# A change to a kernel

A Trainium2 kernel in raw Bass. Each change is traced through the code before it is run; then its result is given, and at the end why.

## The inputs

From the reference program:

~~~python
kernel_name = 'mk_macaron_d1_jaxref_r4_bfeb35'
_drawn_inputs = setup_inputs
def setup_inputs(seed: int=0):
    np.random.seed(seed)
    _w = jnp.asarray
    def _L0_attn_setup():
        import jax, jax.numpy as jnp
        import numpy as np
        B, S, D = (4, 1024, 256)
        H = 16
        HD = D // H
        def feature_map(x):
            return jnp.exp(-jnp.square(x) * 0.5)
        key = jax.random.key(seed)
        ks = jax.random.split(key, 9)
        s = 1.0 / np.sqrt(D)
        return {'x': jax.random.normal(ks[0], (B, S, D), dtype=jnp.float32), 'Wq': jax.random.normal(ks[1], (D, D), dtype=jnp.float32) * s, 'bq': jax.random.normal(ks[2], (D,), dtype=jnp.float32) * s, 'Wk': jax.random.normal(ks[3], (D, D), dtype=jnp.float32) * s, 'bk': jax.random.normal(ks[4], (D,), dtype=jnp.float32) * s, 'Wv': jax.random.normal(ks[5], (D, D), dtype=jnp.float32) * s, 'bv': jax.random.normal(ks[6], (D,), dtype=jnp.float32) * s, 'Wo': jax.random.normal(ks[7], (D, D), dtype=jnp.float32) * s, 'bo': jax.random.normal(ks[8], (D,), dtype=jnp.float32) * s}
    _L0_attn_in = _L0_attn_setup()
    def _L0_ffn_setup():
        import jax, jax.numpy as jnp
        import numpy as np
        CAPACITY_FACTOR = 1.25
        key = jax.random.key(seed)
        k1, k2, k3, k4 = jax.random.split(key, 4)
        B, T, D, F, E = (4, 1024, 256, 1024, 8)
        s = 0.02
        return {'x': jax.random.normal(k1, (B, T, D), dtype=jnp.float32), 'wg': jax.random.normal(k2, (D, E), dtype=jnp.float32) * s, 'W1': jax.random.normal(k3, (E, D, F), dtype=jnp.float32) * s, 'b1': jnp.zeros((E, F), dtype=jnp.float32), 'W2': jax.random.normal(k4, (E, F, D), dtype=jnp.float32) * s, 'b2': jnp.zeros((E, D), dtype=jnp.float32)}
    _L0_ffn_in = _L0_ffn_setup()
    _d = {'L0_attn_x': _L0_attn_in['x'], 'L0_attn_Wq': _L0_attn_in['Wq'], 'L0_attn_bq': _L0_attn_in['bq'], 'L0_attn_Wk': _L0_attn_in['Wk'], 'L0_attn_bk': _L0_attn_in['bk'], 'L0_attn_Wv': _L0_attn_in['Wv'], 'L0_attn_bv': _L0_attn_in['bv'], 'L0_attn_Wo': _L0_attn_in['Wo'], 'L0_attn_bo': _L0_attn_in['bo'], 'L0_ffn_wg': _L0_ffn_in['wg'], 'L0_ffn_W1': _L0_ffn_in['W1'], 'L0_ffn_b1': _L0_ffn_in['b1'], 'L0_ffn_W2': _L0_ffn_in['W2'], 'L0_ffn_b2': _L0_ffn_in['b2']}
    _x0 = _d['L0_attn_x']
    _d['L0_attn_x'] = jax.random.normal(jax.random.fold_in(jax.random.key(seed), 1), (8, 512, 256), dtype=_x0.dtype)
    del _x0
    return _d
def setup_inputs(seed=0):
    import zlib
    import numpy as np
    out = dict(_drawn_inputs(seed))
    spreads = {'L0_ffn_b1': (0.0, 0.8), 'L0_ffn_b2': (0.0, 0.776)}
    factors = {'L0_attn_bq': 5.461,
     'L0_attn_bk': 5.699,
     'L0_attn_bo': 7.665,
     'L0_ffn_wg': 3.876,
     'L0_ffn_W1': 5.173,
     'L0_ffn_W2': 4.786}
    for name, (base, spread) in spreads.items():
        noise = np.random.default_rng([zlib.crc32(name.encode()), seed]).standard_normal(out[name].shape)
        drawn = base * np.exp(spread * noise) if base else spread * noise
        out[name] = jnp.asarray(drawn.astype(out[name].dtype))
    for name, factor in factors.items():
        out[name] = (out[name] * factor).astype(out[name].dtype)
    return out
~~~

## The kernel

This version passes the check below. Parts that the changes do not touch are left out, as marked.

~~~python
from contextlib import ExitStack
import concourse.bass as bass
from concourse import mybir
F32 = mybir.dt.float32
F32R = mybir.dt.float32r
BF16 = mybir.dt.bfloat16
I32 = mybir.dt.int32
U32 = mybir.dt.uint32
ALU = mybir.AluOpType
ACT = mybir.ActivationFunctionType
AX = mybir.AxisListType
P = 128
N, D, E, F = 4096, 256, 8, 1024
HD = 16
KD, FB = D // P, F // P
T = N // P
TC = 4
C = T // TC
CW = TC * P
CAP = int(N / E * 1.25) + 1
SL = CAP + CAP % 2
ST = -(-SL // P)
TAIL = SL - (ST - 1) * P
GA = 3
GROUPS = ((0, GA * P, 0, GA), (GA * P, SL, GA, ST))
HW = GROUPS[0][1]
MEAN, RSTD, WGT, TOK, ROW = D, D + 1, D + 2, D + 3, D + 4
# ... lines 28 to 36 stand in the diff
            return ctx.enter_context(nc.sbuf_tensor(name, shape, dt))
        def sem(name):
            return ctx.enter_context(nc.semaphore(name))
        slots = nc.dram_tensor("slots", (E * SL, ROW), F32, kind="Internal").ap()
        x1 = nc.dram_tensor("x1", (N, D), F32, kind="Internal").ap()
        bank = [ctx.enter_context(nc.psum_tensor(f"bank{i}", [P, 512], F32)) for i in range(8)]
        xe = sb("xe", [P, T, ROW])
        raw1, raw2 = sb("raw1", [P, KD * F]), sb("raw2", [P, FB * D])
        w1h, w1l = sb("w1h", [P, 2, KD * F], F32R), sb("w1l", [P, 2, KD * F], F32R)
        w2h, w2l = sb("w2h", [P, 2, FB * D], F32R), sb("w2l", [P, 2, FB * D], F32R)
        hi_part, lo_part = sb("hi_part", [P, FB * SL], F32R), sb("lo_part", [P, FB * SL], F32R)
        zth, ztl = sb("zth", [P, KD, SL], F32R), sb("ztl", [P, KD, SL], F32R)
# ... lines 49 to 55 stand in the diff
        first_code = sb("first_code", [P, E])
        code_i = sb("code_i", [P, E], I32)
        slot_pos = sb("slot_pos", [P, ST])
        pos_i = sb("pos_i", [P, ST], I32)
        tok_i = sb("tok_i", [P, T], I32)
        zero_row = sb("zero_row", [P, ROW])
        nbias = sb("nbias", [P, 2, TC])
        stats = sb("stats", [P, 2, TC, 6])
        dlt, code, ranks = (sb(n, [P, TC, E]) for n in ("dlt", "code", "ranks"))
        hot = sb("hot", [P, TC, E], BF16)
        col = sb("col", [P, 8, TC])
        base = sb("base", [P, E])
# ... lines 68 to 73 stand in the diff
            room[t.name] = a + n
            return t[:, a:a + n]
        arena = sb("arena", [P, 7 * KD * CW])
        za, zr = (cut(arena, TC * D).rearrange("p (t d) -> p t d", t=TC) for _ in range(2))
# ... lines 78 to 85 left out
        xs = lend(2 * ST, ROW).rearrange("p (b t) c -> p b t c", b=2)
        hbuf, zs, b2s, ro, xb = lend(NH, HW), lend(GA, D), lend(2, D), lend(NRO, D), lend(2, D)
# ... lines 88 to 93 left out
        hh = hi_part[:].rearrange("p (f n) -> p f n", f=FB)
        hl = lo_part[:].rearrange("p (f n) -> p f n", f=FB)
# ... lines 96 to 98 left out
        s_x = [sem(f"s_x{c}") for c in range(C)]
        s_small = sem("s_small")
        s_wa = sem("s_wa")
        s_shape = sem("s_shape")
        s_const = sem("s_const")
        s_conv = sem("s_conv")
        s_zero = sem("s_zero")
        s_init = sem("s_init")
        s_wah, s_wal = sem("s_wah"), sem("s_wal")
        r_st, r_ag, r_ve, r_rs, r_nb, r_z = (sem(f"r_{n}") for n in ("st", "ag", "ve", "rs", "nb", "z"))
        a_st, a_ag, a_ve, a_rs, a_z = (sem(f"a_{n}") for n in ("st", "ag", "ve", "rs", "z"))
        r_t, r_tc, r_lg = sem("r_t"), sem("r_tc"), sem("r_lg")
        rt_pick, rt_slot, rt_exp, rt_cnt, rt_used = (
            sem(f"rt_{n}") for n in ("pick", "slot", "exp", "cnt", "used"))
        s_disp = sem("s_disp")
        a_t, a_zh, a_zl, a_bo = sem("a_t"), sem("a_zh"), sem("a_zl"), sem("a_bo")
        a_qkv, a_ev, a_pair, a_exp = (sem(f"a_{n}") for n in ("qkv", "ev", "pair", "exp"))
        a_cf, a_o, a_oh, a_ol, a_y, a_x2 = (sem(f"a_{n}") for n in ("cf", "o", "oh", "ol", "y", "x2"))
# ... lines 117 to 123 stand in the diff
        e_out = [sem(f"e_out{i}") for i in range(NRO)]
        x_rows = x.rearrange("(p t) d -> p t d", p=P)
        x1_rows = x1.rearrange("(p t) d -> p t d", p=P)
        out_rows = out.rearrange("(p t) d -> p t d", p=P)
# ... lines 128 to 133 stand in the diff
            def tiles(c):
                return slice(TC * c, TC * c + TC)
# ... lines 136 to 207 stand in the diff
            g_.memset(upto_f[:], 1.0)
            g_.memset(head_f[:], 1.0)
            g_.memset(half[:], -0.5)
            g_.memset(base[:], 0.0)
            g_.iota(tok_i[:], pattern=[[1, T]], base=0, channel_multiplier=T)
            g_.iota(pos_i[:], pattern=[[P, ST]], base=0, channel_multiplier=1)
            g_.iota(code_i[:], pattern=[[-1, E]], base=E, channel_multiplier=0).then_inc(s_shape, 1)
            pool.wait_ge(s_shape, 1)
            g_.affine_select(out=ident[:], in_=ident[:], compare_op=ALU.not_equal, fill=1.0, base=0,
# ... lines 217 to 223 left out
            g_.affine_select(out=blk, in_=blk, compare_op=ALU.is_ge, fill=0.0, base=HD - 1,
                             pattern=[[HD, P // HD], [0, HD]], channel_multiplier=-1).then_inc(s_const, 1)
            def rstd(ve, rs, c, n):
                pool.wait_ge(ve, n + 1)
                v = xe[:, TC * c:TC * c + TC, RSTD]
                g_.tensor_tensor(v, v, half[:], ALU.pow).then_inc(rs, 1)
            def dispatch(c, n):
                pool.wait_ge(rt_slot, SLOT * (n + 1))
                if n == 0:
                    pool.wait_ge(s_zero, 16)
                for t in range(TC * c, TC * c + TC):
# ... lines 235 to 252 stand in the diff
                if c >= 2:
                    dispatch(c - 2, c - 2)
            results(0)
            def add_bo(c):
                pool.wait_ge(a_z, c + 1)
                for t in range(TC * c, TC * c + TC):
                    i = g_.tensor_tensor(xe[:, t, 0:D], xe[:, t, 0:D], bos[:], ALU.add)
                i.then_inc(a_bo, 1)
            def pair(c, m):
                pool.wait_ge(a_ev, 6 * c + 2 * m + 2)
                g_.tensor_tensor(sqq[:, m, :], sqq[:, m, :], sqk[:, m, :], ALU.add).then_inc(a_pair, 1)
# ... lines 264 to 280 left out
        def _(act):
            s_ = nc.scalar
            def router_copy(c, ffn):
                n = C * ffn + c
                for k in range(KD):
                    act.wait_ge(r_t, KD * n + k + 1)
                    after(act, r_lg, n)
                    s_.copy(zrt[:, k, :], bank[k][:]).then_inc(r_tc, 1)
            def router_exp(n):
                act.wait_ge(rt_pick, PICK * n + 3)
                s_.activation(dlt[:], dlt[:], ACT.Exp).then_inc(rt_exp, 1)
            def router_norm(c, n):
                act.wait_ge(r_nb, n + 1)
                after(act, r_t, KD * n)
                for i in range(TC):
                    t = TC * c + i
# ... lines 297 to 334 stand in the diff
                if c >= 1:
                    router_exp(c - 1)
# ... lines 337 to 376 stand in the diff
                        act.wait_ge(a_t, KD * c + k + 1)
                        after(act, a_qkv, 6 * (c - 1))
                        s_.copy(zh[c % 2][:, k, :], bank[k][:]).then_inc(a_zh, 1)
                def o_hi(c, m):
                    act.wait_ge(a_o, KD * c + m + 1)
                    after(act, a_y, 2 * c)
                    s_.copy(oh[:, m, :], ob[:, m, :]).then_inc(a_oh, 1)
                def squares(c, m):
                    for i, (sq, which) in enumerate(((sqq, 0), (sqk, 1))):
# ... lines 386 to 388 left out
                        s_.activation(sq[:, m, :], bank[2 + u % 3][:], ACT.Square,
                                      bias=bqs[:, which, m:m + 1]).then_inc(a_ev, 1)
                def head_exp(c, m):
                    act.wait_ge(a_pair, KD * c + m + 1)
                    s_.activation(sqq[:, m, :], sqq[:, m, :], ACT.Exp, scale=-0.5).then_inc(a_exp, 1)
                def values(c):
                    for m in range(KD):
# ... lines 396 to 398 left out
                        s_.activation(vb[:, m, :], bank[2 + u % 3][:], ACT.Identity,
                                      bias=bqs[:, 2, m:m + 1]).then_inc(a_ev, 1)
# ... lines 401 to 422 left out
        def _(dve):
            v_ = nc.vector
            pieces = lambda a: a.rearrange("p k m d -> p (k m d)")
            def tile_stats(c, n, st, par, i):
                v_.bn_stats(stats[:, par, i, :], xe[:, TC * c + i, 0:D]).then_inc(st, 1)
            def ln_moments(c, n, st, ag, ve, par):
# ... lines 429 to 433 left out
                v_.tensor_scalar(v, v, EPS, None, ALU.add).then_inc(ve, 1)
            def router_bias(c, n):
                dve.wait_ge(r_rs, n + 1)
                v_.scalar_tensor_tensor(out=nbias[:, n % 2, :], in0=xe[:, TC * c:TC * c + TC, MEAN], scalar=-1.0,
                                        in1=xe[:, TC * c:TC * c + TC, RSTD], op0=ALU.mult,
                                        op1=ALU.mult).then_inc(r_nb, 1)
# ... lines 440 to 470 left out
            def slot(c, n, i):
# ... lines 472 to 488 left out
                elif i == 6:
                    dve.wait_ge(rt_slot, SLOT * n + 6)
                    q = v_.tensor_scalar(col[:, 6, :], col[:, 5, :], float(CAP), FAR, ALU.is_gt, ALU.mult)
                elif i == 7:
                    q = v_.tensor_tensor(col[:, 7, :], col[:, 5, :], col[:, 4, :], ALU.add)
                elif i == 8:
                    dve.wait_ge(rt_slot, SLOT * n + 8)
                    q = v_.tensor_tensor(slot_i[:, tiles], col[:, 7, :], col[:, 6, :], ALU.add)
                elif i == 9:
                    q = v_.tensor_copy(xe[:, tiles, TOK], tok_i[:, tiles])
                q.then_inc(rt_slot, 1)
            def route_end(ffn):
# ... lines 501 to 569 stand in the diff
            v_.tensor_copy(first_code[:], code_i[:]).then_inc(s_conv, 1)
            dve.wait_ge(s_conv, 1)
            for s in range(-1, C + 2):
                new, old = 0 <= s + 1 < C, 0 <= s - 1 < C
# ... lines 574 to 583 left out
                if new:
                    router_bias(s + 1, s + 1)
                if old:
# ... lines 587 to 637 stand in the diff
                v_.tensor_tensor(w1l[:, 1, :], raw1[:], w1h[:, 1, :].bitcast(F32), ALU.subtract).then_inc(s_wal, 1)
                def z_lo(c):
                    for m in range(KD):
                        dve.wait_ge(a_zh, KD * c + m + 1)
                        v_.tensor_tensor(zl[c % 2][:, m, :], bank[m][:], zh[c % 2][:, m, :].bitcast(F32),
                                         ALU.subtract).then_inc(a_zl, 1)
                def weigh(c, m):
                    dve.wait_ge(a_cf, KD * c + m + 1)
                    dve.wait_ge(a_ev, 6 * c + 5 + m)
                    after(dve, a_ol, KD * (c - 1) + m + 1)
                    after(dve, a_oh, KD * (c - 1) + m + 1)
                    v_.tensor_tensor(ob[:, m, :], bank[5][:], vb[:, m, :], ALU.mult).then_inc(a_o, 1)
# ... lines 650 to 653 left out
                def add_y(c, h):
                    dve.wait_ge(a_bo, c + 1)
                    h += 2 * c
                    dve.wait_ge(a_y, h + 1)
                    xt = xe[:, 2 * h:2 * h + 2, 0:D]
                    v_.tensor_tensor(xt, bank[6][:].rearrange("p (t d) -> p t d", t=2), xt,
                                     ALU.add).then_inc(a_x2, 1)
# ... lines 661 to 714 left out
        def _(pe):
# ... lines 716 to 734 left out
            def counts(n):
                pe.wait_ge(rt_pick, PICK * n + 5)
                after(pe, rt_slot, SLOT * n)
                h = hot[:].rearrange("p t e -> p (t e)")
                w = TC * E
                t_.matmul(bank[5][:, 0:w], upto[:], h, start=True, stop=False)
                for i in range(1, TC):
                    t_.matmul(bank[5][:, E * i:w], ones[:], h[:, 0:w - E * i], start=False, stop=(i == TC - 1))
# ... lines 743 to 787 stand in the diff
                    after(pe, r_tc, KD * s)
                    turn(s, s, zr, r_z, r_t)
                if s >= 1:
                    counts(s - 1)
# ... lines 792 to 822 stand in the diff
                    which, m = ((0, 0), (1, 0), (0, 1), (1, 1), (2, 0), (2, 1))[i]
                    u = 6 * c + i
                    pe.wait_ge(a_zl, KD * (c + 1))
                    pe.wait_ge(s_wal, 1)
                    after(pe, a_ev, u - 2)
                    ms = slice(m * P, (m + 1) * P)
                    for k in range(KD):
                        q = three(bank[2 + u % 3][:], wah[:, k, which, ms], wal[:, k, which, ms],
                                  zh[c % 2][:, k, :], zl[c % 2][:, k, :], k == 0, k == KD - 1)
                    q.then_inc(a_qkv, 1)
                def coeff(c, m):
# ... lines 834 to 837 left out
                    t_.matmul(bank[5][:], head_f[:], sqq[:, m, :], start=True, stop=True).then_inc(a_cf, 1)
                def project(c, h):
# ... lines 840 to 846 left out
                    q.then_inc(a_y, 1)
# ... lines 848 to 876 left out
def kernel(L0_attn_x, L0_attn_Wq, L0_attn_bq, L0_attn_Wk, L0_attn_bk, L0_attn_Wv, L0_attn_bv, L0_attn_Wo,
           L0_attn_bo, L0_ffn_wg, L0_ffn_W1, L0_ffn_b1, L0_ffn_W2, L0_ffn_b2):
    import numpy as np
    import concourse.bacc as bacc
# ... lines 881 to 892 stand in the diff
        "bo": a(np.asarray(L0_attn_bo).reshape(1, D)),
        "wg": a(np.asarray(L0_ffn_wg).reshape(KD, P, E).transpose(1, 0, 2)),
    }
# ... lines 896 to 898 left out
    out = nc.dram_tensor("out", (N, D), F32, kind="ExternalOutput").ap()
    macaron(nc, *args, out)
    r = run_bass_kernel_spmd(nc, [arrays], core_ids=[0])
    return a(r.results[0]["out"].reshape(P, T, D).transpose(1, 0, 2)).reshape(_OUT)
~~~

## The check

Each version is built for the chip and then run in the instruction-level simulator with its race detector on. The run must end, and the outputs must be finite and agree with the reference within bounds. A version can fail by a data race, a semaphore race, a deadlock, NaN or inf, wrong values, a read of memory that it has not written, or a refusal by the build. The simulator fills memory that was never written with NaN and refuses most reads of bytes that still belong to an earlier tile. The race detector takes semaphore waits and drains, with what follows from them, as order. Queue order serves between TensorE's matmuls and transposes, except in the row-tile case below; on another engine it does not order a compute instruction's write after an earlier compute instruction's read, whatever the distance. It also counts as data races, when nothing orders them, two engines on one PSUM bank and 32-partition quadrant, reads included; two matmuls from different row tiles of one tiling mode into one bank and quadrant; and two Pool instructions in which different Q7 cores both read or both write the same 16 partitions, the cores being counted from each operand's start partition. A wait on an engine's compute instruction covers its earlier compute instructions. Most reads of SBUF or PSUM bytes last written under another tensor's name are refused, padding included.

## Change 1, to the kernel above

~~~diff
--- before.py
+++ after.py
@@ -28,9 +28,24 @@
 EPS = 1e-5
 FAR = 1.0e6
 NH, NRO, NY = 4, 3, ST
+SURE = ST - 2
 ZP = 48
 PICK, SLOT = 7, 10
 HU = 2 * FB
+EC = 2
+class Turn:
+    def __init__(self, ffn, i, b):
+        self.b = b
+        self.e = 2 * i + b
+        self.n = i + E // 2 * ffn
+        self.g = self.n * 2 + b + EC
+def turns(ffn, engine):
+    with engine.Fori(0, E // 2 - 1) as i:
+        yield Turn(ffn, i, 0), Turn(ffn, i, 1), False
+        yield Turn(ffn, i, 1), Turn(ffn, i + 1, 0), False
+    i = E // 2 - 1
+    yield Turn(ffn, i, 0), Turn(ffn, i, 1), False
+    yield Turn(ffn, i, 1), Turn(ffn + 1, 0, 0), True
 def macaron(nc, x, w12, b1, b2, wa, bqkv, bo, wg, out):
     with ExitStack() as ctx:
         def sb(name, shape, dt=F32):
@@ -49,7 +64,7 @@
         ident, upto_f, ones_f, head_f = (sb(n, [P, P]) for n in ("ident", "upto_f", "ones_f", "head_f"))
         upto, ones = sb("upto", [P, P], BF16), sb("ones", [P, P], BF16)
         wgs = sb("wgs", [P, KD, E])
-        b1s = sb("b1s", [P, E * FB])
+        b1s = sb("b1s", [P, 2, FB])
         bqs = sb("bqs", [P, 3, KD])
         bos = sb("bos", [P, D])
         half = sb("half", [P, TC])
@@ -68,6 +83,7 @@
         unused = sb("unused", [P, E, ST])
         slot_i = sb("slot_i", [P, T], U32)
         tok_idx = sb("tok_idx", [P, 2, ST], U32)
+        filled = sb("filled", [P, E], I32)
         room = {}
         def cut(t, n):
             a = room.get(t.name, 0)
@@ -117,7 +133,7 @@
         s_x2st = sem("s_x2st")
         e_raw1, e_raw2 = sem("e_raw1"), sem("e_raw2")
         e_w1h, e_w1l, e_w2h, e_w2l = sem("e_w1h"), sem("e_w1l"), sem("e_w2h"), sem("e_w2l")
-        e_xs, e_b2 = [sem("e_xs0"), sem("e_xs1")], [sem("e_b20"), sem("e_b21")]
+        e_xs, e_b1, e_b2 = ([sem(f"e_{n}0"), sem(f"e_{n}1")] for n in ("xs", "b1", "b2"))
         e_z, e_tz, e_zh, e_zl = (sem(f"e_{n}") for n in ("z", "tz", "zh", "zl"))
         e_l1, e_g, e_hh, e_hl = sem("e_l1"), sem("e_g"), sem("e_hh"), sem("e_hl")
         e_y, e_xb, e_ro, e_idx = sem("e_y"), sem("e_xb"), sem("e_ro"), sem("e_idx")
@@ -128,6 +144,9 @@
         def after(e, s, n):
             if n > 0:
                 e.wait_ge(s, n)
+        def credit(e, *sems):
+            for s, n in sems:
+                e.sem_inc(s, EC * n)
         block = ctx.enter_context(nc.Block())
         @block.sync
         def _(sp):
@@ -136,72 +155,67 @@
             for c in range(C):
                 sp.dma_start(xe[:, tiles(c), 0:D], x_rows[:, tiles(c)]).then_inc(s_x[c], 16)
                 if c == 0:
-                    for dst, src in ((wgs, wg), (b1s, b1), (bqs, bqkv)):
+                    for dst, src in ((wgs, wg), (bqs, bqkv)):
                         sp.dma_start(dst[:], src).then_inc(s_small, 16)
                     sp.dma_start(bos[:], bo.partition_broadcast(P)[:, 0, :]).then_inc(s_small, 16)
                 if c == 1:
                     sp.wait_ge(s_const, 1)
                     sp.dma_start(slots.rearrange("(p a) c -> p a c", p=ZP),
                                  zero_row[0:ZP, None, :].broadcast_to([ZP, E * SL // ZP, ROW])).then_inc(s_zero, 16)
-            def weights1(g):
-                if g == E + 1:
-                    sp.wait_ge(s_wal, 1)
-                after(sp, e_w1l, KD * g)
-                sp.dma_start(raw1[:], w12[g % E, :, 0:KD * F]).then_inc(e_raw1, 16)
-            def weights2(g):
-                after(sp, e_w2l, KD * g)
-                sp.dma_start(raw2[:], w12[g % E, :, KD * F:]).then_inc(e_raw2, 16)
-            weights1(0)
-            weights2(0)
+            def weights1(x):
+                sp.wait_ge(e_w1l, KD * x.g)
+                sp.dma_start(raw1[:], w12[bass.ds(x.e * P, P), 0:KD * F]).then_inc(e_raw1, 16)
+            def weights2(x):
+                sp.wait_ge(e_w2l, KD * x.g)
+                sp.dma_start(raw2[:], w12[bass.ds(x.e * P, P), KD * F:]).then_inc(e_raw2, 16)
+            def rows_of(x):
+                sp.wait_ge(e_ro, NY * (x.g - 1))
+                full = (ST - 1) * P
+                sp.dma_start(xs[:, x.b, 0:ST - 1, :],
+                             slots[bass.ds(x.e * SL, full)].rearrange("(j p) c -> p j c", p=P)).then_inc(e_xs[x.b], 16)
+                sp.dma_start(xs[0:TAIL, x.b, ST - 1, :], slots[bass.ds(x.e * SL + full, TAIL)]).then_inc(e_xs[x.b], 16)
+                sp.dma_start(b1s[:, x.b, :], b1[bass.ds(x.e * P, P)]).then_inc(e_b1[x.b], 16)
+                sp.dma_start(b2s[:, x.b, :], b2[bass.ds(x.e, 1)].partition_broadcast(P)[:, 0, :]).then_inc(e_b2[x.b], 16)
+            weights1(Turn(0, 0, 0))
+            weights2(Turn(0, 0, 0))
             for c in range(C):
                 sp.wait_ge(s_x[c], 16)
                 sp.dma_start(x1_rows[:, tiles(c)], xe[:, tiles(c), 0:D]).then_inc(s_init, 16)
-            def rows_of(g):
-                e, b = g % E, g % 2
-                if e == 0:
-                    sp.wait_ge(s_disp, 16 * T * (g // E + 1))
-                    sp.wait_ge((s_init, s_x2st)[g // E], 16 * C)
-                if e >= 2:
-                    sp.wait_ge(e_ro, NY * (g - 1))
-                else:
-                    sp.wait_ge(rt_used, g // E + 1)
-                base = e * SL
-                full = (ST - 1) * P
-                sp.dma_start(xs[:, b, 0:ST - 1, :],
-                             slots[base:base + full].rearrange("(j p) c -> p j c", p=P)).then_inc(e_xs[b], 16)
-                sp.dma_start(xs[0:TAIL, b, ST - 1, :], slots[base + full:base + SL]).then_inc(e_xs[b], 16)
-                sp.dma_start(b2s[:, b, :], b2[e:e + 1].partition_broadcast(P)[:, 0, :]).then_inc(e_b2[b], 16)
             for ffn in range(2):
-                g0 = E * ffn
-                rows_of(g0)
-                rows_of(g0 + 1)
+                sp.wait_ge(s_disp, 16 * T * (ffn + 1))
+                sp.wait_ge((s_init, s_x2st)[ffn], 16 * C)
+                sp.wait_ge(rt_used, 5 * (ffn + 1))
+                rows_of(Turn(ffn, 0, 0))
+                rows_of(Turn(ffn, 0, 1))
                 if ffn == 0:
-                    weights1(1)
-                weights2(g0 + 1)
-                for e in range(E):
-                    g = g0 + e
-                    if e < E - 2 or ffn == 0 and e == E - 2:
-                        weights1(g + 2)
-                        weights2(g + 2)
-                    if e + 1 == E and ffn == 0:
-                        sp.wait_ge(e_w1l, KD * (E + 1))
-                        sp.dma_start(raw1[:], wa).then_inc(s_wa, 16)
-                    if e + 2 < E:
-                        rows_of(g + 2)
+                    weights1(Turn(0, 0, 1))
+                weights2(Turn(ffn, 0, 1))
+                with sp.Fori(0, E // 2 - 1) as i:
+                    for b in range(2):
+                        x = Turn(ffn, i + 1, b)
+                        weights1(x)
+                        weights2(x)
+                        rows_of(x)
                 if ffn == 0:
+                    weights1(Turn(1, 0, 0))
+                    weights2(Turn(1, 0, 0))
+                    sp.wait_ge(e_w1l, KD * (Turn(1, 0, 0).g + 1))
+                    sp.dma_start(raw1[:], wa).then_inc(s_wa, 16)
                     for i in range(NRO):
-                        sp.wait_ge(e_out[i], 16 * (E * NY // NRO))
+                        sp.wait_ge(e_out[i], 16 * (E + EC) * (NY // NRO))
                     for c in range(C):
                         sp.dma_start(xe[:, tiles(c), 0:D], x1_rows[:, tiles(c)]).then_inc(s_x[c], 16)
-                    weights1(E + 1)
+                    sp.wait_ge(s_wal, 1)
+                    weights1(Turn(1, 0, 1))
                     for c in range(C):
                         sp.wait_ge(a_x2, 2 * (c + 1))
                         sp.dma_start(out_rows[:, tiles(c)], xe[:, tiles(c), 0:D]).then_inc(s_x2st, 16)
             for i in range(NRO):
-                sp.wait_ge(e_out[i], 16 * (2 * E * NY // NRO))
+                sp.wait_ge(e_out[i], 16 * (2 * E + EC) * (NY // NRO))
         @block.gpsimd
         def _(pool):
             g_ = nc.gpsimd
+            credit(pool, *((q, 16 * NY // NRO) for q in e_out))
             g_.memset(zero_row[:], 0.0).then_inc(s_const, 1)
             g_.memset(ident[:], 0.0)
             g_.memset(ones_f[:], 1.0)
@@ -235,18 +249,27 @@
                     g_.indirect_dma_start(out=slots, out_offset=bass.IndirectOffsetOnAxis(ap=slot_i[:, t:t + 1], axis=0),
                                           in_=xe[:, t, :], in_offset=None, bounds_check=E * SL - 1,
                                           oob_is_err=False).then_inc(s_disp, 16)
+            def scatter(x, ffn, j):
+                rows = P if j < ST - 1 else TAIL
+                pool.wait_ge((s_init, s_x2st)[ffn], 16 * C)
+                pool.wait_ge(e_ro, NY * x.g + j + 1)
+                g_.indirect_dma_start(out=(x1, out)[ffn], out_offset=bass.IndirectOffsetOnAxis(
+                    ap=tok_idx[0:rows, x.b, j:j + 1], axis=0), in_=ro[0:rows, j % NRO, :], in_offset=None,
+                    bounds_check=N - 1, oob_is_err=False).then_inc(e_out[j % NRO], 16)
             def results(ffn):
-                dst = (x1, out)[ffn]
-                pool.wait_ge((s_init, s_x2st)[ffn], 16 * C)
-                for y in range(E * NY):
-                    yy = ffn * E * NY + y
-                    g, j = yy // NY, yy % NY
-                    rows = P if j < ST - 1 else TAIL
-                    pool.wait_ge(e_idx, 2 * (g + 1))
-                    pool.wait_ge(e_ro, yy + 1)
-                    g_.indirect_dma_start(out=dst, out_offset=bass.IndirectOffsetOnAxis(
-                        ap=tok_idx[0:rows, g % 2, j:j + 1], axis=0), in_=ro[0:rows, yy % NRO, :], in_offset=None,
-                        bounds_check=N - 1, oob_is_err=False).then_inc(e_out[yy % NRO], 16)
+                pool.wait_ge(rt_used, 5 * (ffn + 1))
+                for x, y, last in turns(ffn, pool):
+                    count = pool.value_load(filled[0:1, bass.ds(x.e, 1)])
+                    pool.wait_ge(e_idx, 2 * (x.g + 1))
+                    for j in range(ST):
+                        if j < SURE:
+                            scatter(x, ffn, j)
+                            continue
+                        with pool.If(count > j * P):
+                            scatter(x, ffn, j)
+                        with pool.Else():
+                            pool.wait_ge(e_out[j % NRO], 16 * (NY // NRO * x.g + j // NRO))
+                            pool.sem_inc(e_out[j % NRO], 16)
             for c in range(C + 2):
                 if c < C:
                     rstd(r_ve, r_rs, c, c)
@@ -297,38 +320,36 @@
                     q = s_.activation(zr[:, i, :], xe[:, t, 0:D], ACT.Identity, bias=nbias[:, n % 2, i:i + 1],
                                       scale=xe[:, t, RSTD:RSTD + 1])
                 q.then_inc(r_z, 1)
-            def gelu(g, gi, fs):
+            def gelu(x, gi, fs):
                 c0, c1, t0, t1 = GROUPS[gi]
                 for f in fs:
-                    u = HU * g + FB * gi + f
-                    h = hbuf[:, u % NH, 0:c1 - c0]
+                    i = FB * gi + f
+                    u = HU * x.g + i
+                    h = hbuf[:, i % NH, 0:c1 - c0]
                     act.wait_ge(e_l1, u + 1)
-                    after(act, e_hl, u + 1 - NH)
-                    e = g % E
-                    s_.activation(h, bank[2 + u % 4][:, 0:c1 - c0], ACT.Gelu,
-                                  bias=b1s[:, e * FB + f:e * FB + f + 1]).then_inc(e_g, 1)
+                    act.wait_ge(e_hl, u + 1 - NH)
+                    s_.activation(h, bank[2 + i % 4][:, 0:c1 - c0], ACT.Gelu, bias=b1s[:, x.b, f:f + 1]).then_inc(e_g, 1)
                     act.wait_ge(e_g, u + 1)
-                    after(act, e_y, NY * (g - 1) + t1)
+                    act.wait_ge(e_y, NY * (x.g - 1) + t1)
                     s_.copy(hh[:, f, c0:c1], h).then_inc(e_hh, 1)
-            def slots_hi(g, gi):
+            def slots_hi(x, gi):
                 c0, c1, t0, t1 = GROUPS[gi]
-                act.wait_ge(e_tz, ST * g + t1)
-                after(act, e_l1, HU * (g - 1) + FB * (gi + 1))
+                act.wait_ge(e_tz, ST * x.g + t1)
+                act.wait_ge(e_l1, HU * (x.g - 1) + FB * (gi + 1))
                 for k in range(KD):
                     s_.copy(zth[:, k, c0:c1], bank[k][:, 0:c1 - c0]).then_inc(e_zh, 1)
-            def w1_hi(g, k):
-                act.wait_ge(e_raw1, 16 * (g + 1))
-                after(act, e_l1, HU * (g - 1))
-                if g == E + 1:
-                    act.wait_ge(a_y, 2 * C)
+            def w1_hi(x, k):
+                act.wait_ge(e_raw1, 16 * (x.g - EC + 1))
+                act.wait_ge(e_l1, HU * (x.g - 1))
                 ks = slice(k * F, (k + 1) * F)
-                s_.copy(w1h[:, g % 2, ks], raw1[:, ks]).then_inc(e_w1h, 1)
-            def w2_hi(g, k):
-                act.wait_ge(e_raw2, 16 * (g + 1))
-                after(act, e_y, NY * (g - 1))
+                s_.copy(w1h[:, x.b, ks], raw1[:, ks]).then_inc(e_w1h, 1)
+            def w2_hi(x, k):
+                act.wait_ge(e_raw2, 16 * (x.g - EC + 1))
+                act.wait_ge(e_y, NY * (x.g - 1))
                 ks = slice(k * FB * D // 2, (k + 1) * FB * D // 2)
-                s_.copy(w2h[:, g % 2, ks], raw2[:, ks]).then_inc(e_w2h, 1)
-            act.wait_ge(s_small, 64)
+                s_.copy(w2h[:, x.b, ks], raw2[:, ks]).then_inc(e_w2h, 1)
+            credit(act, (e_g, HU), (e_hh, HU), (e_zh, 2 * KD), (e_w1h, KD), (e_w2h, KD))
+            act.wait_ge(s_small, 48)
             for c in range(C + 1):
                 if c < C:
                     router_norm(c, c)
@@ -337,40 +358,44 @@
                 if c < C:
                     router_copy(c, 0)
             for k in range(KD):
-                w1_hi(0, k)
+                w1_hi(Turn(0, 0, 0), k)
             for k in range(KD):
-                w2_hi(0, k)
+                w2_hi(Turn(0, 0, 0), k)
             for ffn in range(2):
-                g0 = E * ffn
-                slots_hi(g0, 0)
-                gelu(g0, 0, range(0, 3))
-                slots_hi(g0, 1)
-                gelu(g0, 0, range(3, 8))
-                for e in range(E):
-                    g, more = g0 + e, e + 1 < E
-                    if g + 1 < 2 * E:
-                        w1_hi(g + 1, 0)
-                    gelu(g, 1, range(0, 3))
-                    gelu(g, 1, range(3, 6))
-                    if g + 1 < 2 * E:
-                        w1_hi(g + 1, 1)
-                    gelu(g, 1, range(6, 8))
-                    if more:
-                        slots_hi(g + 1, 0)
-                        gelu(g + 1, 0, range(0, 3))
-                    if g + 1 < 2 * E:
-                        w2_hi(g + 1, 0)
-                    if more:
-                        gelu(g + 1, 0, range(3, 6))
-                    if g + 1 < 2 * E:
-                        w2_hi(g + 1, 1)
-                    if more:
-                        gelu(g + 1, 0, range(6, 8))
-                        slots_hi(g + 1, 1)
+                first = Turn(ffn, 0, 0)
+                act.wait_ge(e_b1[0], 16 * (first.n + 1))
+                if ffn == 1:
+                    act.wait_ge(a_y, 2 * C)
+                slots_hi(first, 0)
+                gelu(first, 0, range(0, 3))
+                slots_hi(first, 1)
+                gelu(first, 0, range(3, 8))
+                for x, y, last in turns(ffn, act):
+                    split = not (last and ffn == 1)
+                    if split:
+                        w1_hi(y, 0)
+                    gelu(x, 1, range(0, 3))
+                    gelu(x, 1, range(3, 6))
+                    if split:
+                        w1_hi(y, 1)
+                    gelu(x, 1, range(6, 8))
+                    if not last:
+                        act.wait_ge(e_b1[y.b], 16 * (y.n + 1))
+                        slots_hi(y, 0)
+                        gelu(y, 0, range(0, 3))
+                    if split:
+                        w2_hi(y, 0)
+                    if not last:
+                        gelu(y, 0, range(3, 6))
+                    if split:
+                        w2_hi(y, 1)
+                    if not last:
+                        gelu(y, 0, range(6, 8))
+                        slots_hi(y, 1)
                 if ffn == 1:
                     break
                 act.wait_ge(s_wa, 16)
-                act.wait_ge(e_l1, HU * E)
+                act.wait_ge(e_l1, HU * (E + EC))
                 s_.copy(w1h[:, 1, :], raw1[:]).then_inc(s_wah, 1)
                 def z_hi(c):
                     for k in range(KD):
@@ -501,69 +526,74 @@
                 dve.wait_ge(rt_slot, SLOT * C * (ffn + 1))
                 v_.tensor_scalar(col[:].rearrange("p a b -> p (a b)")[:, 0:E], base[:], float(CAP), None,
                                  ALU.min).then_inc(rt_used, 1)
-                dve.wait_ge(rt_used, 4 * ffn + 1)
+                dve.wait_ge(rt_used, 5 * ffn + 1)
                 v_.tensor_tensor(unused[:], slot_pos[:].unsqueeze(1).broadcast_to([P, E, ST]),
                                  col[:].rearrange("p a b -> p (a b)")[:, 0:E].unsqueeze(2).broadcast_to([P, E, ST]),
                                  ALU.is_ge).then_inc(rt_used, 1)
-                dve.wait_ge(rt_used, 4 * ffn + 2)
+                dve.wait_ge(rt_used, 5 * ffn + 2)
                 v_.tensor_scalar(unused[:], unused[:], FAR, None, ALU.mult).then_inc(rt_used, 1)
+                v_.tensor_copy(filled[:], col[:].rearrange("p a b -> p (a b)")[:, 0:E]).then_inc(rt_used, 1)
                 v_.memset(base[:], 0.0).then_inc(rt_used, 1)
-            def w1_lo(g, k):
-                dve.wait_ge(e_w1h, KD * g + k + 1)
+            def w1_lo(x, k):
+                dve.wait_ge(e_w1h, KD * x.g + k + 1)
                 ks = slice(k * F, (k + 1) * F)
-                v_.tensor_tensor(w1l[:, g % 2, ks], raw1[:, ks], w1h[:, g % 2, ks].bitcast(F32),
+                v_.tensor_tensor(w1l[:, x.b, ks], raw1[:, ks], w1h[:, x.b, ks].bitcast(F32),
                                  ALU.subtract).then_inc(e_w1l, 1)
-            def w2_lo(g, k):
-                dve.wait_ge(e_w2h, KD * g + k + 1)
+            def w2_lo(x, k):
+                dve.wait_ge(e_w2h, KD * x.g + k + 1)
                 ks = slice(k * FB * D // 2, (k + 1) * FB * D // 2)
-                v_.tensor_tensor(w2l[:, g % 2, ks], raw2[:, ks], w2h[:, g % 2, ks].bitcast(F32),
+                v_.tensor_tensor(w2l[:, x.b, ks], raw2[:, ks], w2h[:, x.b, ks].bitcast(F32),
                                  ALU.subtract).then_inc(e_w2l, 1)
-            def slots_z(g, gi):
-                b, (c0, c1, t0, t1) = g % 2, GROUPS[gi]
-                dve.wait_ge(e_xs[b], 32 * (g // 2 + 1))
-                after(dve, e_tz, ST * g + t0)
+            def slots_z(x, gi):
+                b, (c0, c1, t0, t1) = x.b, GROUPS[gi]
+                dve.wait_ge(e_xs[b], 32 * (x.n + 1))
+                dve.wait_ge(e_tz, ST * x.g + t0)
                 for j in range(t0, t1):
                     rows = P if j < ST - 1 else TAIL
                     v_.tensor_scalar(zs[0:rows, j - t0, :], xs[0:rows, b, j, 0:D], xs[0:rows, b, j, MEAN:MEAN + 1],
                                      xs[0:rows, b, j, RSTD:RSTD + 1], ALU.subtract, ALU.mult).then_inc(e_z, 1)
-            def slots_lo(g, gi):
+            def slots_lo(x, gi):
                 c0, c1, t0, t1 = GROUPS[gi]
                 for k in range(KD):
-                    n = (2 * g + gi) * KD + k
-                    dve.wait_ge(e_zh, n + 1)
+                    dve.wait_ge(e_zh, (2 * x.g + gi) * KD + k + 1)
                     v_.tensor_tensor(ztl[:, k, c0:c1], bank[k][:, 0:c1 - c0], zth[:, k, c0:c1].bitcast(F32),
                                      ALU.subtract).then_inc(e_zl, 1)
-            def goals(g):
-                b, e = g % 2, g % E
-                dve.wait_ge(rt_used, 4 * (g // E + 1))
-                if g >= 2:
-                    for i in range(NRO):
-                        dve.wait_ge(e_out[i], 16 * NY // NRO * (g - 1))
-                v_.tensor_tensor(tok_idx[:, b, 0:ST - 1], xs[:, b, 0:ST - 1, TOK], unused[:, e, 0:ST - 1],
-                                 ALU.add).then_inc(e_idx, 1)
-                v_.tensor_tensor(tok_idx[0:TAIL, b, ST - 1:ST], xs[0:TAIL, b, ST - 1, TOK:TOK + 1],
-                                 unused[0:TAIL, e, ST - 1:ST], ALU.add).then_inc(e_idx, 1)
-            def hidden(g, gi, fs):
+            def goals(x):
+                for i in range(NRO):
+                    dve.wait_ge(e_out[i], 16 * NY // NRO * (x.g - 1))
+                v_.tensor_tensor(tok_idx[:, x.b, 0:ST - 1], xs[:, x.b, 0:ST - 1, TOK],
+                                 unused[:, bass.ds(x.e, 1), 0:ST - 1].squeeze(1), ALU.add).then_inc(e_idx, 1)
+                v_.tensor_tensor(tok_idx[0:TAIL, x.b, ST - 1:ST], xs[0:TAIL, x.b, ST - 1, TOK:TOK + 1],
+                                 unused[0:TAIL, bass.ds(x.e, 1), ST - 1:ST].squeeze(1), ALU.add).then_inc(e_idx, 1)
+            def hidden(x, gi, fs):
                 c0, c1, t0, t1 = GROUPS[gi]
                 for f in fs:
-                    u = HU * g + FB * gi + f
-                    dve.wait_ge(e_hh, u + 1)
-                    v_.tensor_tensor(hl[:, f, c0:c1], hbuf[:, u % NH, 0:c1 - c0], hh[:, f, c0:c1].bitcast(F32),
+                    i = FB * gi + f
+                    dve.wait_ge(e_hh, HU * x.g + i + 1)
+                    v_.tensor_tensor(hl[:, f, c0:c1], hbuf[:, i % NH, 0:c1 - c0], hh[:, f, c0:c1].bitcast(F32),
                                      ALU.subtract).then_inc(e_hl, 1)
-            def result(g, j):
-                b, yy = g % 2, NY * g + j
+            def result(x, j):
+                yy = NY * x.g + j
                 rows = P if j < ST - 1 else TAIL
-                w = xs[0:rows, b, j, WGT:WGT + 1]
+                w = xs[0:rows, x.b, j, WGT:WGT + 1]
                 if j == 0:
-                    dve.wait_ge(e_b2[b], 16 * (g // 2 + 1))
-                v_.scalar_tensor_tensor(out=xb[0:rows, yy % 2, :], in0=b2s[0:rows, b, :], scalar=w,
-                                        in1=xs[0:rows, b, j, 0:D], op0=ALU.mult, op1=ALU.add).then_inc(e_xb, 1)
+                    dve.wait_ge(e_b2[x.b], 16 * (x.n + 1))
+                v_.scalar_tensor_tensor(out=xb[0:rows, j % 2, :], in0=b2s[0:rows, x.b, :], scalar=w,
+                                        in1=xs[0:rows, x.b, j, 0:D], op0=ALU.mult, op1=ALU.add).then_inc(e_xb, 1)
                 dve.wait_ge(e_xb, yy + 1)
+                dve.wait_ge(e_out[j % NRO], 16 * (NY // NRO * x.g + j // NRO))
                 dve.wait_ge(e_y, yy + 1)
-                after(dve, e_out[yy % NRO], 16 * (yy // NRO))
-                v_.scalar_tensor_tensor(out=ro[0:rows, yy % NRO, :], in0=bank[6 + yy % 2][0:rows, 0:D], scalar=w,
-                                        in1=xb[0:rows, yy % 2, :], op0=ALU.mult, op1=ALU.add).then_inc(e_ro, 1)
-            dve.wait_ge(s_const, 2)
+                v_.scalar_tensor_tensor(out=ro[0:rows, j % NRO, :], in0=bank[6 + j % 2][0:rows, 0:D], scalar=w,
+                                        in1=xb[0:rows, j % 2, :], op0=ALU.mult, op1=ALU.add).then_inc(e_ro, 1)
+            def result_if(x, count, j):
+                with dve.If(count > j * P):
+                    result(x, j)
+                with dve.Else():
+                    dve.wait_ge(e_ro, NY * x.g + j)
+                    dve.sem_inc(e_xb, 1)
+                    dve.sem_inc(e_ro, 1)
+            credit(dve, (e_w1l, KD), (e_w2l, KD), (e_z, ST), (e_zl, 2 * KD), (e_idx, 2), (e_hl, HU), (e_xb, NY),
+                   (e_ro, NY))
             v_.tensor_copy(upto[:], upto_f[:])
             v_.tensor_copy(ones[:], ones_f[:])
             v_.tensor_copy(slot_pos[:], pos_i[:])
@@ -587,51 +617,52 @@
                     for i in range(SLOT):
                         slot(s - 1, s - 1, i)
             for k in range(KD):
-                w1_lo(0, k)
+                w1_lo(Turn(0, 0, 0), k)
             for k in range(KD):
-                w2_lo(0, k)
+                w2_lo(Turn(0, 0, 0), k)
             for ffn in range(2):
                 route_end(ffn)
-                g0 = E * ffn
-                slots_z(g0, 0)
-                goals(g0)
-                slots_lo(g0, 0)
-                hidden(g0, 0, range(0, 3))
-                slots_z(g0, 1)
-                slots_lo(g0, 1)
-                hidden(g0, 0, range(3, 8))
-                for e in range(E):
-                    g, more = g0 + e, e + 1 < E
-                    hidden(g, 1, range(0, 3))
-                    if g + 1 < 2 * E:
-                        w1_lo(g + 1, 0)
-                    result(g, 0)
-                    hidden(g, 1, range(3, 6))
-                    if more:
-                        slots_z(g + 1, 0)
-                        goals(g + 1)
-                    result(g, 1)
-                    hidden(g, 1, range(6, 8))
-                    if g + 1 < 2 * E:
-                        w1_lo(g + 1, 1)
-                    if more:
-                        slots_lo(g + 1, 0)
-                    result(g, 2)
-                    if more:
-                        hidden(g + 1, 0, range(0, 3))
-                        slots_z(g + 1, 1)
-                    result(g, 3)
-                    if more:
-                        hidden(g + 1, 0, range(3, 6))
-                    if g + 1 < 2 * E:
-                        w2_lo(g + 1, 0)
-                    result(g, 4)
-                    if more:
-                        hidden(g + 1, 0, range(6, 8))
-                        slots_lo(g + 1, 1)
-                    if g + 1 < 2 * E:
-                        w2_lo(g + 1, 1)
-                    result(g, 5)
+                first = Turn(ffn, 0, 0)
+                slots_z(first, 0)
+                goals(first)
+                slots_lo(first, 0)
+                hidden(first, 0, range(0, 3))
+                slots_z(first, 1)
+                slots_lo(first, 1)
+                hidden(first, 0, range(3, 8))
+                for x, y, last in turns(ffn, dve):
+                    split = not (last and ffn == 1)
+                    count = dve.value_load(filled[0:1, bass.ds(x.e, 1)])
+                    hidden(x, 1, range(0, 3))
+                    if split:
+                        w1_lo(y, 0)
+                    result(x, 0)
+                    hidden(x, 1, range(3, 6))
+                    if not last:
+                        slots_z(y, 0)
+                        goals(y)
+                    result(x, 1)
+                    hidden(x, 1, range(6, 8))
+                    if split:
+                        w1_lo(y, 1)
+                    if not last:
+                        slots_lo(y, 0)
+                    result(x, 2)
+                    if not last:
+                        hidden(y, 0, range(0, 3))
+                        slots_z(y, 1)
+                    result(x, 3)
+                    if not last:
+                        hidden(y, 0, range(3, 6))
+                    if split:
+                        w2_lo(y, 0)
+                    result_if(x, count, 4)
+                    if not last:
+                        hidden(y, 0, range(6, 8))
+                        slots_lo(y, 1)
+                    if split:
+                        w2_lo(y, 1)
+                    result_if(x, count, 5)
                 if ffn == 1:
                     break
                 dve.wait_ge(s_wah, 1)
@@ -743,45 +774,53 @@
                 for i in range(TC):
                     q = t_.matmul(total_ps, ones[:], h[:, E * i:E * (i + 1)], start=(i == 0), stop=(i == TC - 1))
                 q.then_inc(rt_cnt, 1)
-            def slots_t(g, gi):
+            def slots_t(x, gi):
                 c0, c1, t0, t1 = GROUPS[gi]
-                after(pe, e_zl, KD * (2 * g + gi))
+                pe.wait_ge(e_zl, KD * (2 * x.g + gi))
                 for j in range(t0, t1):
                     rows = P if j < ST - 1 else TAIL
-                    pe.wait_ge(e_z, ST * g + j + 1)
+                    if j < ST - 1:
+                        pe.wait_ge(e_z, ST * x.g + j + (2 if j == ST - 2 else 1))
                     for k in range(KD):
                         q = t_.transpose(bank[k][:, (j - t0) * P:(j - t0) * P + rows],
                                          zs[0:rows, j - t0, k * P:(k + 1) * P], ident[0:rows, 0:rows])
                     q.then_inc(e_tz, 1)
-            def layer1(g, gi, fs):
+            def layer1(x, gi, fs):
                 c0, c1, t0, t1 = GROUPS[gi]
-                pe.wait_ge(e_zl, KD * (2 * g + gi + 1))
-                pe.wait_ge(e_w1l, KD * (g + 1))
-                wh, wl = (w[:, g % 2, :].rearrange("p (k f) -> p k f", k=KD) for w in (w1h, w1l))
+                pe.wait_ge(e_zl, KD * (2 * x.g + gi + 1))
+                pe.wait_ge(e_w1l, KD * (x.g + 1))
+                wh, wl = (w[:, x.b, :].rearrange("p (k f) -> p k f", k=KD) for w in (w1h, w1l))
                 for f in fs:
-                    u = HU * g + FB * gi + f
-                    after(pe, e_g, u - 3)
-                    o = bank[2 + u % 4][:, 0:c1 - c0]
+                    i = FB * gi + f
+                    pe.wait_ge(e_g, HU * x.g + i - 3)
+                    o = bank[2 + i % 4][:, 0:c1 - c0]
                     for k in range(KD):
                         ks = slice(f * P, (f + 1) * P)
                         q = three(o, wh[:, k, ks], wl[:, k, ks], zth[:, k, c0:c1], ztl[:, k, c0:c1],
                                   k == 0, k == KD - 1)
                     q.then_inc(e_l1, 1)
-            def layer2(g, j):
+            def layer2(x, j):
                 gi = 0 if j < GA else 1
-                yy = NY * g + j
+                yy = NY * x.g + j
                 rows = P if j < ST - 1 else TAIL
-                pe.wait_ge(e_hl, HU * g + FB * (gi + 1))
-                pe.wait_ge(e_w2l, KD * (g + 1))
-                after(pe, e_ro, yy - 1)
-                o = bank[6 + yy % 2][0:rows, 0:D]
-                wh, wl = (w[:, g % 2, :].rearrange("p (f d) -> p f d", f=FB) for w in (w2h, w2l))
+                pe.wait_ge(e_hl, HU * x.g + FB * (gi + 1))
+                pe.wait_ge(e_w2l, KD * (x.g + 1))
+                pe.wait_ge(e_ro, yy - 1)
+                o = bank[6 + j % 2][0:rows, 0:D]
+                wh, wl = (w[:, x.b, :].rearrange("p (f d) -> p f d", f=FB) for w in (w2h, w2l))
                 for f in range(FB):
                     ns = slice(j * P, j * P + rows)
                     q = three(o, hh[:, f, ns], hl[:, f, ns], wh[:, f, :], wl[:, f, :], f == 0, f == FB - 1)
                 q.then_inc(e_y, 1)
+            def layer2_if(x, count, j):
+                with pe.If(count > j * P):
+                    layer2(x, j)
+                with pe.Else():
+                    pe.wait_ge(e_y, NY * x.g + j)
+                    pe.sem_inc(e_y, 1)
+            credit(pe, (e_tz, ST), (e_l1, HU), (e_y, NY))
             pe.wait_ge(s_const, 2)
-            pe.wait_ge(s_small, 64)
+            pe.wait_ge(s_small, 48)
             pe.wait_ge(s_conv, 1)
             for s in range(C + 1):
                 if s < C:
@@ -792,31 +831,31 @@
                 if s < C:
                     router_logits(s)
             for ffn in range(2):
-                g0 = E * ffn
-                slots_t(g0, 0)
-                layer1(g0, 0, range(0, 3))
-                slots_t(g0, 1)
-                layer1(g0, 0, range(3, 8))
-                for e in range(E):
-                    g, more = g0 + e, e + 1 < E
-                    layer1(g, 1, range(0, 3))
-                    layer2(g, 0)
-                    layer1(g, 1, range(3, 6))
-                    layer2(g, 1)
-                    layer1(g, 1, range(6, 8))
-                    if more:
-                        slots_t(g + 1, 0)
-                    layer2(g, 2)
-                    if more:
-                        layer1(g + 1, 0, range(0, 3))
-                    layer2(g, 3)
-                    if more:
-                        layer1(g + 1, 0, range(3, 6))
-                    layer2(g, 4)
-                    if more:
-                        layer1(g + 1, 0, range(6, 8))
-                        slots_t(g + 1, 1)
-                    layer2(g, 5)
+                first = Turn(ffn, 0, 0)
+                slots_t(first, 0)
+                layer1(first, 0, range(0, 3))
+                slots_t(first, 1)
+                layer1(first, 0, range(3, 8))
+                for x, y, last in turns(ffn, pe):
+                    count = pe.value_load(filled[0:1, bass.ds(x.e, 1)])
+                    layer1(x, 1, range(0, 3))
+                    layer2(x, 0)
+                    layer1(x, 1, range(3, 6))
+                    layer2(x, 1)
+                    layer1(x, 1, range(6, 8))
+                    if not last:
+                        slots_t(y, 0)
+                    layer2(x, 2)
+                    if not last:
+                        layer1(y, 0, range(0, 3))
+                    layer2(x, 3)
+                    if not last:
+                        layer1(y, 0, range(3, 6))
+                    layer2_if(x, count, 4)
+                    if not last:
+                        layer1(y, 0, range(6, 8))
+                        slots_t(y, 1)
+                    layer2_if(x, count, 5)
                 if ffn == 1:
                     break
                 def qkv(c, i):
@@ -881,12 +920,12 @@
     from concourse.bass_utils import run_bass_kernel_spmd
     a = np.ascontiguousarray
     wa = np.stack([L0_attn_Wq, L0_attn_Wk, L0_attn_Wv, L0_attn_Wo], 1)
-    w1 = np.asarray(L0_ffn_W1).reshape(E, KD, P, F).transpose(0, 2, 1, 3).reshape(E, P, KD * F)
-    w2 = np.asarray(L0_ffn_W2).reshape(E, FB, P, D).transpose(0, 2, 1, 3).reshape(E, P, FB * D)
+    w1 = np.asarray(L0_ffn_W1).reshape(E, KD, P, F).transpose(0, 2, 1, 3).reshape(E * P, KD * F)
+    w2 = np.asarray(L0_ffn_W2).reshape(E, FB, P, D).transpose(0, 2, 1, 3).reshape(E * P, FB * D)
     arrays = {
         "x": a(np.asarray(L0_attn_x).reshape(T, P, D).transpose(1, 0, 2).reshape(N, D)),
-        "w12": a(np.concatenate([w1, w2], 2)),
-        "b1": a(np.asarray(L0_ffn_b1).reshape(E, FB, P).transpose(2, 0, 1).reshape(P, E * FB)),
+        "w12": a(np.concatenate([w1, w2], 1)),
+        "b1": a(np.asarray(L0_ffn_b1).reshape(E, FB, P).transpose(0, 2, 1).reshape(E * P, FB)),
         "b2": a(np.asarray(L0_ffn_b2)),
         "wa": a(wa.reshape(KD, P, 4 * D).transpose(1, 0, 2).reshape(P, KD * 4 * D)),
         "bqkv": a(np.stack([L0_attn_bq, L0_attn_bk, L0_attn_bv]).reshape(3, KD, P).transpose(2, 0, 1)),
~~~

### Trace

1. Hunks in diff order.
- Constants: `SURE = 4`, `EC = 2`, class `Turn` (e, n, g with g starting at 2), and generator `turns` built on `Fori`.
- `b1s` shrinks to [P, 2, FB]. `filled` [P, E] I32 is new. `e_b1` pair is new. `credit` is new.
- SP: the `b1s` load leaves the start, and weights, rows, b1 and b2 are loaded by dynamic slice in a loop.
- Pool: credit on `e_out`; `results` in turns, with `If`/`Else` around scatters 4 and 5.
- ACT: gelu, slots_hi, w1_hi and w2_hi take a Turn; credits; `s_small` 48.
- DVE: `filled` and a fifth `rt_used`; all expert helpers take a Turn; `result_if`; credits; the lines just before `v_.tensor_copy(upto[:], upto_f[:])` are replaced.
- PE: the same for slots_t, layer1, layer2 and layer2_if. Host: w12 and b1 are reshaped.

2. Constants. CAP = int(640) + 1 = 641, SL = 642, ST = 6, TAIL = 642 - 640 = 2, NY = 6, NRO = 3. NY is a multiple of 2 and 3, and HU = 16 is a multiple of 4. So `j % 2`, `j % NRO` and `i % 4` choose the same buffers and banks as the old `yy` and `u` forms.

3. Do the turns cover each expert once? `Fori(0, 3)` yields pairs (0,1),(1,2), then (2,3),(3,4), then (4,5),(5,6). The tail gives (6,7) and (7, Turn(ffn+1, 0, 0)), whose g is 8·(ffn+1)+2. All eight appear as x once.

4. Do the credits match g starting at 2? `e_w1l` receives 2·2 = 4, and SP's first wait is `KD * x.g` = 4. `e_tz` receives 12, and the first `slots_z` waits for 12. `e_zl` receives 8, and the first `slots_t` waits for KD·4 = 8. `e_out` receives 2·32 = 64, and the first result waits for 16·(2·2+0) = 64; j = 3 needs 80, which is scatter 0. The last `e_out` wait is 16·(16+2)·2 = 576, which is 64 plus 32 increments of 16. These counts hold.

5. `raw1` across the attention part: before `wa`, SP waits for `KD * (10 + 1)` = 22, which is credit 4 plus nine turns of 2. `weights1(Turn(1, 0, 1))` now follows `sp.wait_ge(s_wal, 1)`, so `wa` has been read. ACT's later w1_hi at g = 11 waits for `e_raw1` 160, ten loads, the load being the tenth. The removed `a_y` wait is restated before `slots_hi(first, 0)` for ffn 1.

6. `goals` loses `dve.wait_ge(rt_used, 4 * ...)`. Does anything order its read of `unused`? `slots_z` before it waits on `e_xs`, which comes from a DMA issued after `sp.wait_ge(rt_used, 5 * (ffn + 1))`. The five increments are min, is_ge, mult, filled and memset, so 5 covers both `unused` and `filled`. PE's `value_load` of `filled` follows a wait on `e_z`, behind that same `e_xs`; Pool waits on `rt_used` itself. Closed.

7. Skipped tiles. `count > 512` governs j = 4 and `count > 640` governs j = 5, so 5 runs only when 4 does. PE's `Else` waits for `e_y` NY·g+j before adding 1. DVE's waits for `e_ro` NY·g+j before adding to `e_xb` and `e_ro`, and Pool's waits for `e_out` of j-3 before adding 16. In each case earlier increments have landed. Rows past `count` had FAR indices, so leaving out their scatter drops nothing.

8. Reuse of `b1s[:, x.b]`: the load waits for `e_ro` NY·(g-1), the end of turn g-2. Even when tiles 4 and 5 are skipped, result 3 of that turn needs layer2 of j = 3, which waits for `e_hl` HU·g+16, hence after every gelu of the turn. ACT waits for `e_b1` 16·(n+1) before reading. Sound.

9. `slots_t` has no wait of its own at j = 5. At j = 4 it waits for ST·g+6, which covers the tail. Good.

10. `s_small`: three loads remain (wgs, bqs, bos), 48 in all, and both printed waits say 48. Host layout: w12 is (E·P, 4096) joined on axis 1, and b1 is (E·P, FB), each matching its `bass.ds(x.e * P, P)`.

11. The removed line at the head of the DVE program needs its own check. The diff has `-            dve.wait_ge(s_const, 2)`, followed by the definition of `result_if` and `credit(dve, ...)`. The next line is the unchanged `v_.tensor_copy(upto[:], upto_f[:])`. Does a wait remain between the start of the DVE stream and this copy? Above it stand only function definitions, as printed, and the omitted spans there sit inside them. `credit` contains `e.sem_inc` alone. The first DVE wait that executes is `dve.wait_ge(s_conv, 1)`, after all four copies, and DVE itself raises `s_conv`.

12. Who writes the copies' sources? Pool does: `g_.memset(upto_f[:], 1.0)`, the ones_f memset, `iota(pos_i)`, `iota(code_i)`, and the affine selects, ending with `.then_inc(s_const, 1)`, the second increment. Pool's credits and those memsets run on another engine, and the Trainium skill's architecture page says engines run in parallel with order only through semaphores. Thus DVE's read of `upto_f`, `ones_f`, `pos_i` and `code_i` is unordered with Pool's writes on every schedule.

13. Could another wait repair it? PE waits for `s_const` 2 and for `s_conv`, but that orders PE only. DVE's copies begin after a few `sem_inc`s, while Pool must first clear `zero_row`, `ident` and `ones_f`. DVE probably reads bytes not yet written, so `upto` could hold NaN and the counts go wrong too. Those effects follow from the same missing order.

14. Weighing: turns, credits, skips and buffer reuse close. The lost `s_const` wait does not: DVE reads four Pool-written tensors with no semaphore between, at the very start. The unordered pair is certain; a report of unwritten memory or NaN depends on timing and comes second. The forecast is a data race on `upto_f` and its neighbours.

Verdict before the run: it fails with a data race (chance of passing: 4 in 100).

### Result

The version read memory that it had not written, or went out of bounds.

~~~text
RuntimeError: Attempt to read data for sbuf tensor upto_f (id: 18) accessed memory that's uninitialized
~~~

## Trying a fix

Steps 11 to 13 found this: `upto_f` in the message is the source of the first DVE copy, and `uninitialized` means Pool's memset had not written it. Of the outcomes step 14 weighed, the unwritten read came first. The repair restores the lost `s_const` wait of 2.

~~~diff
--- before.py
+++ after.py
@@ -595,4 +595,5 @@
             credit(dve, (e_w1l, KD), (e_w2l, KD), (e_z, ST), (e_zl, 2 * KD), (e_idx, 2), (e_hl, HU), (e_xb, NY),
                    (e_ro, NY))
+            dve.wait_ge(s_const, 2)
             v_.tensor_copy(upto[:], upto_f[:])
             v_.tensor_copy(ones[:], ones_f[:])
~~~

The second `s_const` increment sits on Pool's last affine select, so the wait covers `upto_f`, `ones_f`, `pos_i`, `code_i`, and also `base` and `tok_i`, which DVE uses later. Pool reaches it without needing DVE, so no deadlock arises. The risk is a fault that the early stop hid: a count across the dynamic loops, a skipped tile, or a register-sliced access. The printed counts agree, which favours a pass. Chance of passing: 82 in 100.

The patched version stopped with an error in the simulator.

~~~text
RuntimeError: Attempt to update semaphore #176 e_out0 in software dma but it must start at 0 and instead its value is 64
~~~

### A second try, on top of the first

The first cause held and its fault is gone; the run now shows another that it hid. The message says semaphore #176, `e_out0`, must start at 0 for a software DMA but holds 64. That 64 is the line `credit(pool, *((q, 16 * NY // NRO) for q in e_out))`: EC = 2 times 32. Step 4 counted it but not who raises it. Scatters issued from Pool complete on `e_out`, so the first one needs 0. The repair drops this credit and counts waits from `x.g - EC`. `goals` would then wait below zero, so it moves after `result(x, 2)`: results 0 to 2 have already waited for every earlier turn's scatters. Pool's `Else` raises the same semaphore by hand; it issues a TAIL-row scatter of FAR indices instead, leaving `e_out` to DMAs alone.

~~~diff
--- before.py
+++ after.py
@@ -203,5 +203,5 @@
                     sp.dma_start(raw1[:], wa).then_inc(s_wa, 16)
                     for i in range(NRO):
-                        sp.wait_ge(e_out[i], 16 * (E + EC) * (NY // NRO))
+                        sp.wait_ge(e_out[i], 16 * E * (NY // NRO))
                     for c in range(C):
                         sp.dma_start(xe[:, tiles(c), 0:D], x1_rows[:, tiles(c)]).then_inc(s_x[c], 16)
@@ -212,9 +212,8 @@
                         sp.dma_start(out_rows[:, tiles(c)], xe[:, tiles(c), 0:D]).then_inc(s_x2st, 16)
             for i in range(NRO):
-                sp.wait_ge(e_out[i], 16 * (2 * E + EC) * (NY // NRO))
+                sp.wait_ge(e_out[i], 16 * 2 * E * (NY // NRO))
         @block.gpsimd
         def _(pool):
             g_ = nc.gpsimd
-            credit(pool, *((q, 16 * NY // NRO) for q in e_out))
             g_.memset(zero_row[:], 0.0).then_inc(s_const, 1)
             g_.memset(ident[:], 0.0)
@@ -250,6 +249,6 @@
                                           in_=xe[:, t, :], in_offset=None, bounds_check=E * SL - 1,
                                           oob_is_err=False).then_inc(s_disp, 16)
-            def scatter(x, ffn, j):
-                rows = P if j < ST - 1 else TAIL
+            def scatter(x, ffn, j, live=P):
+                rows = min(live, P if j < ST - 1 else TAIL)
                 pool.wait_ge((s_init, s_x2st)[ffn], 16 * C)
                 pool.wait_ge(e_ro, NY * x.g + j + 1)
@@ -269,6 +268,5 @@
                             scatter(x, ffn, j)
                         with pool.Else():
-                            pool.wait_ge(e_out[j % NRO], 16 * (NY // NRO * x.g + j // NRO))
-                            pool.sem_inc(e_out[j % NRO], 16)
+                            scatter(x, ffn, j, TAIL)
             for c in range(C + 2):
                 if c < C:
@@ -560,6 +558,4 @@
                                      ALU.subtract).then_inc(e_zl, 1)
             def goals(x):
-                for i in range(NRO):
-                    dve.wait_ge(e_out[i], 16 * NY // NRO * (x.g - 1))
                 v_.tensor_tensor(tok_idx[:, x.b, 0:ST - 1], xs[:, x.b, 0:ST - 1, TOK],
                                  unused[:, bass.ds(x.e, 1), 0:ST - 1].squeeze(1), ALU.add).then_inc(e_idx, 1)
@@ -582,5 +578,5 @@
                                         in1=xs[0:rows, x.b, j, 0:D], op0=ALU.mult, op1=ALU.add).then_inc(e_xb, 1)
                 dve.wait_ge(e_xb, yy + 1)
-                dve.wait_ge(e_out[j % NRO], 16 * (NY // NRO * x.g + j // NRO))
+                dve.wait_ge(e_out[j % NRO], 16 * (NY // NRO * (x.g - EC) + j // NRO))
                 dve.wait_ge(e_y, yy + 1)
                 v_.scalar_tensor_tensor(out=ro[0:rows, j % NRO, :], in0=bank[6 + j % 2][0:rows, 0:D], scalar=w,
@@ -642,5 +638,4 @@
                     if not last:
                         slots_z(y, 0)
-                        goals(y)
                     result(x, 1)
                     hidden(x, 1, range(6, 8))
@@ -653,4 +648,5 @@
                         hidden(y, 0, range(0, 3))
                         slots_z(y, 1)
+                        goals(y)
                     result(x, 3)
                     if not last:
~~~

Each `e_out` starts at 0 and gains two DMAs of 16 per turn, so SP's totals become 256 and 512. Result waits start at 0, and later scatters are ordered behind them. The short scatter reads `ro` rows written three tiles earlier and drops them, since every index is FAR. In the second pass SP's wait orders the first `goals`. The early stop may still hide a fault in the loops, which is the main risk. Chance of passing: 73 in 100.

The patched version passed the check.

The run confirms both mends together: the restored wait, and `e_out` fed by scatters alone. That is a cure; the patched version was not run on a chip. The first try's claim that Pool reaches the second `s_const` increment without DVE rests in part on lines 217 to 223, which are left out; the run ended, so no deadlock arose there. The moved `goals` and the `Else` scatter were not tested alone, and whether the hand increment in `Else` would itself be refused stays open. Given up is part of the skip: at j = 4 a two-row scatter remains, and at j = 5 both branches issue the same one.

## Why change 1 failed

Engines run in parallel with only semaphores for order; before the change `dve.wait_ge(s_const, 2)` stood before the copies. The second `s_const` increment is on Pool's last `affine_select`, so waiting for it covers the earlier Pool work.

The second rule is in the Trainium skill's DMA page: a DMA's semaphore is dedicated, and 0 at first DMA use. Before the change only the scatters raised `e_out`.

The first fault could give wrong values on a chip: `upto`, the left operand of the `counts` matmul, could be filled from stale SBUF (not run).

The trace in hindsight. Steps 11 and 12 found the lost wait, but the forecast of the kind of failure went wrong at step 14: "a report of unwritten memory or NaN depends on timing and comes second". Step 13 had said "DVE probably reads bytes not yet written", which is what the message reports, and step 14 set it aside. DVE has eight `sem_inc`s before the copy; Pool has three, then three memsets, before `g_.memset(upto_f[:], 1.0)`. How long each takes is not printed.

Step 4 missed the second fault. Its sums are right, 64 + 32·16 = 576 included, but it asked only whether counts match, not whether a semaphore raised by Pool's scatters may begin at 64. So step 14's "turns, credits, skips and buffer reuse close" is false for the `e_out` credit.

To carry over. When a change replaces a line at the head of an engine's program, check whether the line removed was the wait guarding its first reads, and count both streams up to the read and the write: a consumer that gets there first can meet unwritten memory before a race is reported. When a change gives semaphores a head start, check who raises each one as well as the sums: one that software DMAs issued from Pool complete on has to be 0 at its first such DMA.
